# A change to a kernel

A Trainium2 kernel in raw Bass. Each change is traced through the code before it is run; then its result is given, and at the end why.

## The inputs

From the reference program:

~~~python
kernel_name = 'mk_conv_attn_hybrid_d2_conv_nhwc384_r4_0fae6f'
~~~

The reference program's inputs, by name, type and shape:

~~~text
x: float32 [8, 32, 32, 96]
L0_conv_qkv_w: float32 [96, 288]
L0_conv_qkv_b: float32 [288]
L0_conv_proj_w: float32 [96, 96]
L0_conv_proj_b: float32 [96]
L0_conv_rel_pos_h: float32 [63, 16]
L0_conv_rel_pos_w: float32 [63, 16]
L1_attn_w_attn: float32 [96, 288]
L1_attn_w_proj: float32 [96, 96]
L1_ffn_gate_w: float32 [96, 4]
L1_ffn_gate_b: float32 [4]
L1_ffn_w1: float32 [4, 96, 384]
L1_ffn_b1: float32 [4, 384]
L1_ffn_w2: float32 [4, 384, 96]
L1_ffn_b2: float32 [4, 96]
~~~

## The kernel

This version passes the check below. Parts that the changes do not touch are left out, as marked.

~~~python
from contextlib import ExitStack
import concourse.bass as bass
from concourse import mybir
F32 = mybir.dt.float32
F32R = mybir.dt.float32r
BF16 = mybir.dt.bfloat16
ALU = mybir.AluOpType
ACT = mybir.ActivationFunctionType
AX = mybir.AxisListType.X
B, HS, WS, C = 8, 32, 32, 96
T = HS * WS
NH, HD = 6, 16
P = 128
NT = T // P
HALF = 512
NC = T // HALF
PAIRS = NH // 2
NE, HID = 4, 384
HJ = HID // P
GROUP = C // 32
SCALE = HD ** -0.5
BIG = 1.0e30
WIN = 2 * HS - 1
QUARTERS, QROWS = 4, HS // 4
W_LO, MAX_ROW, W_HI, H_PARTS, QK_ROWS = 0, HS - 1, HS, 2 * HS, 2 * HS + 2 * QROWS
R_H_LO, R_W_LO, R_W_HI, R_H_HI = 0, HS, 2 * HS, 3 * HS
PAIR_LOADS = 16 * (2 * 3 + 1)
GN_EPS, LN_EPS, GATE_EPS = 1e-5, 1e-5, 1e-9
REL_STEP = 4
REL_FILLS = HS // (2 * REL_STEP)
ATT_FILLS = NH * NT
Q_SLOTS = (0, 0, 1, 1, 0, 2)
K_SLOTS = (0, 1, 0, 1, 2, 0)
# ... lines 34 to 39 stand in the diff
def max_steps(layer, heads):
    return [(h, t, kc) for h in heads for t in range(NT) for kc in range(NC) if max_cols(layer, t, kc)]
MAX_STEPS = {"attn0": max_steps(0, range(2, NH)), "attn1": max_steps(1, range(2, NH)), "lead": max_steps(0, range(2))}
PER_PAIR = [len(MAX_STEPS[s]) // (PAIRS - 1) for s in ("attn0", "attn1")]
TAIL = {0: 8, 1: 6}
def stream(layer, p, lead, first):
    later = [("attn0", f) for f in range(2 * PER_PAIR[0])]
    if layer:
        own = [("attn1", f) for f in range(2 * PER_PAIR[1])]
        later = own + [("lead", f) for f in range(len(MAX_STEPS["lead"]))] + later if lead else own
    ends = [0, PER_PAIR[1], 2 * PER_PAIR[1], 2 * PER_PAIR[1] + len(MAX_STEPS["lead"])] if layer else [0, PER_PAIR[0], 2 * PER_PAIR[0], 2 * PER_PAIR[0]]
    begin = ends[p] + TAIL[layer] if p else LEAD if layer else 0 if first else TAIL[1]
    return later[begin:ends[p + 1]], later[ends[p + 1]:ends[p + 1] + TAIL[layer]]
MAXES = [("max", i) for i in range(2 * NT)]
def seq(text):
    names = {"u": "up", "d": "down", "b": "back", "m": "max", "R": "rel", "H": "rhi", "L": "rlo", "v": "val0", "V": "val", "q": "qk"}
    return [(names.get(w.rstrip("0123456789"), w.rstrip("0123456789")), int(w.lstrip("abcdefghijklmnopqrstuvwxyzRHLV") or 0))
            for w in text.split()]
MIX = seq("gate gates u0 u1 R0 d0 H0 L0 H1 L1 v0 u2 d1 v1 ln den R1 u3 d2 u4 H2 L2 u5 res H3 d3 nrm L3 u6 d4 d5 tr R2 H4 L4 q0 q1 lev V0 "
          "d6 V1 H5 L5 u7 u8 R3 d7 H6 L6 H7 L7 u9 b0 d8 b1 u10 m0 m1 m2 m3 d9 m4 m5 m6 u11 m7 m8 m9 d10 m10 m11 b2 d11 m12 m13 m14 m15 b3 tmax")
def there(stage, kind):
    if stage in ("p_gn", "p_qkv0", "p_rel"):
        return kind == "first"
    if stage == "last_turn":
        return kind == "last"
    if stage in ("gn", "qkv0", "rel"):
        return kind in ("first", "second", "body")
    if stage in ("attn1", "turn", "norm", "a"):
        return kind != "first"
    return kind != "last"
def parts(kind):
    return [p for p in ("rel", "a", "next_mix") if there(p, kind)]
def part_of(what):
    return "a" if what[0] in ("up", "down", "back", "gate", "gates") else "rel" if what[0] in ("rel", "rhi", "rlo", "val0") else "next_mix"
def steps(stage, kind):
    return [x for x in MIX if part_of(x) in parts(kind)]
def fills(stage, kind):
    return [x for x in steps(stage, kind) if x[0] in ("up", "max", "tmax", "res", "tr", "qk", "val", "val0")]
def by_act(what):
    return what[0] in ("up", "tr", "tmax", "val", "val0")
_ATT = {"attn0": 1, "attn1": 1}
_PROJ = {"norm": 1, "next_mix": 1}
_DEN = {"turn": 1, "next_mix": 1}
_GN = {"p_gn": 1, "gn": 1}
_LEVELS = {"next_mix": 2}
_QKV0 = {"p_qkv0": 2, "qkv0": 2}
_NORMS = {**_GN, **_PROJ}
INCS = {
    "xt_in": {"gn": 16}, "x0_in": {"attn0": 16}, "out_done": {"a": 16},
    "gstat": _GN, "xnt_gn": _GN,
    "var_ready": _NORMS, "ln_var": _NORMS, "rs0": _NORMS,
    "t_full": {"p_qkv0": 4, "attn1": ATT_FILLS, "attn0": QKV_AT, "qkv0": 2,
               "attn0b": ATT_FILLS - QKV_AT, "rel": 2, "a": NE * HJ, "next_mix": 7 + 2 * NT},
# ... lines 93 to 99 stand in the diff
    "spill_q": {"p_qkv0": 96, "qkv0": 96, "next_mix": 64}, "spill_k": {"p_qkv0": 64, "qkv0": 64, "next_mix": 64},
    "qr_in": {"p_qkv0": 16, "qkv0": 16}, "ab_in": {"p_qkv0": 32, "qkv0": 32},
    "pair_a_in": {"attn0": 2 * PAIR_LOADS}, "pair_b_in": {"attn0": PAIR_LOADS},
    "turn_a_in": {"attn0": 16 * PAIRS}, "turn_b_in": {"attn0": 16 * PAIRS},
    "rel_lead_bf": {"p_rel": NH, "rel": NH}, "spill_rel": {"p_rel": 48, "rel": 48},
    "l1_in": {"next_mix": 32}, "l1_first": {"next_mix": 32},
    "rel_full": {"p_rel": 2 * REL_FILLS, "rel": 2 * REL_FILLS},
    "rel_free": {"p_rel": 2 * REL_FILLS, "rel": 2 * REL_FILLS},
    "rel_lead": {"p_rel": 4 * REL_FILLS, "rel": 4 * REL_FILLS},
    "rowmax": {"attn1": PAIRS - 1, "lead": 1, "attn0": PAIRS - 1},
    "negmax_in": {"attn1": 16 * (PAIRS - 1), "lead": 16, "attn0": 16 * (PAIRS - 1), "next_mix": 16},
    "p_used": {s: ATT_FILLS for s in _ATT},
    "h_used": {"a": NE * (HJ - 1)},
    "au_in": {s: 128 * PAIRS for s in _ATT},
    "lnl": _DEN, "il0": _DEN, "att_ready": _DEN, "xn_tok_ready": _PROJ,
    "gate_max_ready": {"a": 1}, "gate_exp_ready": {"a": 1},
    "pool_chain": {"turn": 4},
    "dve_chain": {"p_gn": 8, "gn": 8, "last_turn": 2, "norm": 8, "a": 12, "next_mix": 10},
}
for _r in "tsmy":
    INCS[f"{_r}_free"] = dict(INCS[f"{_r}_full"])
INCS["ta_free"] = {"p_qkv0": 2, "rel": 2, "a": NE * HJ, "next_mix": 4}
INCS["r_free"] = {"qkv0": 2}
INCS["t_free"] |= {"p_qkv0": 2, "qkv0": 0, "rel": 0, "a": 0, "next_mix": 3 + 2 * NT}
START = 2
def kind_of(it):
    if it is None:
        return "first"
    return "body" if not isinstance(it, int) else {0: "second", B - 2: "pre", B - 1: "last"}.get(it, "body")
def incs(sem, stage, kind):
    table = INCS[sem]
    if stage == "mix":
# ... lines 132 to 136 left out
    return before(sem, "mix", kind) + incs(sem, "mix", kind)
PER = {s: total(s, "body") for s in INCS}
def upto(sem, it, stage, n):
    kind = kind_of(it)
    here = START + before(sem, stage, kind) + n
    if it is None:
        return here
    here += total(sem, "first")
    if kind == "second":
        return here
    if kind == "last":
        return here + total(sem, "second") + (B - 3) * PER[sem] + total(sem, "pre")
    return it * PER[sem] + (total(sem, "second") - PER[sem] + here)
def att_t(layer, n):
    return ("attn0b", n - QKV_AT) if layer == 0 and n >= QKV_AT else (f"attn{layer}", n)
def att_m(layer, p):
    return ("attn1", p - 1) if layer else ("attn0", p - 1) if p else ("lead", 0)
def tile_at(layer, t):
    return t % NC * (NT // NC) + t // NC if layer else t
def next_layer0(it):
    return kind_of(it) in ("first", "second", "body")
def next_lead(it):
    return kind_of(it) != "last"
def t_slot(stage, n):
    return n % 2
def s_bank(stage, n):
    return n % 2
def q_from(layer, kt):
    return kt * P if layer else 0
def build(nc, x_tok, x_t, consts, hots, masks, w_qkv0, b_qkv0, w_p0, b_p0, rel_h, rel_w, w_qkv1, w_p1, gate_w, gate_b,
          w1, b1, w2, b2, out):
    with ExitStack() as ctx:
        def sb(name, shape, dt=F32):
            return ctx.enter_context(nc.sbuf_tensor(name, shape, dt))
        def ps(name, shape):
            return ctx.enter_context(nc.psum_tensor(name, shape, F32))
        sems = {n: ctx.enter_context(nc.semaphore(n)) for n in INCS}
        xt_in = sems["xt_in"]
        x0_in = sems["x0_in"]
        out_done = sems["out_done"]
        gstat = sems["gstat"]
        xnt_gn = sems["xnt_gn"]
        var_ready = sems["var_ready"]
        ln_var = sems["ln_var"]
        rs0 = sems["rs0"]
# ... lines 182 to 188 stand in the diff
        lvl3 = sems["lvl3"]
        pool_chain = sems["pool_chain"]
        lvl3_k1 = sems["lvl3_k1"]
        wide3 = sems["wide3"]
        lev_chain = sems["lev_chain"]
        pair_in = (sems["pair_a_in"], sems["pair_b_in"])
        turn_in = (sems["turn_a_in"], sems["turn_b_in"])
        rel_lead_bf, spill_rel = sems["rel_lead_bf"], sems["spill_rel"]
        spill_q = sems["spill_q"]
        spill_k = sems["spill_k"]
        qr_in = sems["qr_in"]
        ab_in = sems["ab_in"]
        l1_in = sems["l1_in"]
        l1_first = sems["l1_first"]
        rel_lead, rel_full, rel_free = sems["rel_lead"], sems["rel_full"], sems["rel_free"]
        rowmax = sems["rowmax"]
        gsum_full, gsum_free = sems["gsum_full"], sems["gsum_free"]
        negmax_in = sems["negmax_in"]
        p_used = sems["p_used"]
        ta_free = sems["ta_free"]
        h_used = sems["h_used"]
        au_in = sems["au_in"]
        lnl = sems["lnl"]
        il0 = sems["il0"]
        att_ready = sems["att_ready"]
        xn_tok_ready = sems["xn_tok_ready"]
        gate_max_ready = sems["gate_max_ready"]
        gate_exp_ready = sems["gate_exp_ready"]
        dve_chain = sems["dve_chain"]
        t_free, r_free = sems["t_free"], sems["r_free"]
        s_free = sems["s_free"]
        m_free = sems["m_free"]
        y_free = sems["y_free"]
        const_in = ctx.enter_context(nc.semaphore("const_in"))
        setup = ctx.enter_context(nc.semaphore("setup"))
        first_in = ctx.enter_context(nc.semaphore("first_in"))
        ones_set = ctx.enter_context(nc.semaphore("ones_set"))
        first_x = ctx.enter_context(nc.semaphore("first_x"))
        heads_set = ctx.enter_context(nc.semaphore("heads_set"))
        cst = sb("cst", [P, C_END])
        ident = cst[:, C_ID:C_ID + P]
        group = cst[0:C, C_GRP:C_GRP + C]
        ident_b = sb("ident_b", [P, P], BF16)
        mask_q = sb("mask_q", [P, P], BF16)
        mask_k = sb("mask_k", [P, P], BF16)
        wqkv = [sb("wqkv0", [C + 1, 3 * C]), sb("wqkv1", [C, 3 * C])]
        wp = [sb("wp0", [C + 1, C]), sb("wp1", [C, C])]
        gw = sb("gw", [C + 1, NE])
        w1s = sb("w1s", [C + 1, NE * HID])
        w2s = sb("w2s", [P, NE * HJ, C])
        b2s = sb("b2s", [C, NE])
        relt_h = sb("relt_h", [C, WIN], BF16)
        relt_w = sb("relt_w", [C, WS, WS], BF16)
        x0 = sb("x0", [P, NT, C])
# ... lines 243 to 248 stand in the diff
        split = sb("split", [C, 2, 3, T], BF16)
        qr = sb("qr", [C + 1, NH, T], BF16)
        kr = sb("kr", [C + 1, NH, T], BF16)
        qa = sb("qa", [P, NH, T], BF16)
        ka = sb("ka", [P, NH, T], BF16)
        qs = sb("qs", [P, 2, 2, 2, T], F32R)
        ks = sb("ks", [P, 2, 2, T], F32R)
        rel = qs[:, :, :, :, :].rearrange("p s c h t -> p (s c h) t")[:, 0:NH]
        qs_raw, ks_raw, rel_raw = qs[:, :, :, :, :].bitcast(F32), ks[:, :, :, :].bitcast(F32), rel.bitcast(F32)
        vs = [sb(f"v{l}", [P, NT, PAIRS, 3 * HD]) for l in (0, 1)]
        probs = sb("probs", [P, 4, T])
        raw_q, raw_k, rest_k = (kr[0:C, 2 * n:2 * n + 2, :].bitcast(F32).rearrange("p h t -> p (h t)") for n in range(3))
        raw_of, rest_of = (raw_q, raw_k), (xnt[0:C, :], rest_k)
        mx = [sb(f"mx{l}", [P, 2, 2 * NT, NC]) for l in (0, 1)]
        mrow = sb("mrow", [P, 2, 2, 2 * NT])
        negm = [sb("negr", [4 * NT, 2, P], F32R), sb("negb", [2 * NT, 2, P], BF16)]
        negm_raw = [negm[0][:, :, :].bitcast(F32), negm[1]]
        ot = sb("ot", [P, PAIRS, HALF])
        au = sb("au", [C, T])
        lb = sb("lb", [C, T])
        il = sb("il", [C, T])
        relf, relf_w, relr = (lb[:, n * WIN:(n + 1) * WIN] for n in range(3))
        rell = lb[:, 3 * WIN:3 * WIN + 32].bitcast(BF16)[:, 0:WIN]
        rell_w = lb[:, 256:256 + T // 2].bitcast(BF16).rearrange("c (a b) -> c a b", a=WS)
        att = sb("att", [C + 1, T])
        hbuf = probs
        yts = (xg[0:C, :], att[0:C, :])
        res_of = (au, il)
        relr_w = probs[0:C, 1, :].rearrange("c (a b) -> c a b", a=WS)
        copies = probs[0:C, 2:4, :].rearrange("c s t -> c (s t)")
        straight = copies.rearrange("c (a b) -> c a b", b=WIN + 1)[:, :, 0:WIN]
# ... lines 280 to 286 left out
        g4 = sb("g4", [P, 5, NT, NE])
        g16 = sb("g16", [P, 2, NT, NE, NE])
# ... lines 289 to 291 left out
        psOM = ps("psOM", [P, 2, HALF])
        psO, psM = psOM[:, 0, :], psOM[:, 1, :]
# ... lines 294 to 305 left out
        loads = [
# ... lines 307 to 309 left out
            (w1s[0:C, :].rearrange("c (e h) -> c e h", e=NE), w1.rearrange("e c h -> c e h")),
# ... lines 311 to 325 left out
        def _(sp):
# ... lines 327 to 397 left out
            def relative(it, st):
                sp.wait_ge(rel_free, upto("rel_free", it, st, incs("rel_free", st, kind_of(it))))
# ... lines 400 to 405 left out
            def slots1(it):
# ... lines 407 to 413 left out
                sp.wait_ge(rel_full, upto("rel_full", it, "mix", incs("rel_full", "mix", kind_of(it))))
# ... lines 415 to 426 left out
                for p in range(PAIRS):
                    if p + 1 < PAIRS and next_lead(it):
                        sp.wait_ge(negmax_in, upto("negmax_in", it, "attn1", 16 * (p + 1)))
                        load_pair(p)
                    gather(it, 1, p)
            def attention0(it, row):
                sp.wait_ge(t_free, upto("t_free", it, "attn0", 0))
                sp.dma_start(x0[:, :, :], x_tok[row]).then_inc(x0_in, 16)
                turn_quarter(it, 0, 0)
                turn_quarter(it, 0, 1)
                st, n = att_t(0, 2 * NT - 1)
                sp.wait_ge(t_full, upto("t_full", it, st, n + 1))
                load_copy(2, 0)
                gather(it, 0, 0)
                turn_quarter(it, 1, 0)
                load_keys(2)
                turn_quarter(it, 1, 1)
                load_copy(2, 1)
                if next_layer0(it):
                    spill_levels(it, "qkv0")
                gather(it, 0, 1)
                turn_quarter(it, 2, 0)
                turn_quarter(it, 2, 1)
                if next_layer0(it):
                    levels_back(it, "qkv0")
                    sp.wait_ge(pair_in[0], upto("pair_a_in", it, "attn0", 2 * PAIR_LOADS))
                    spill_wide(it, "qkv0")
                gather(it, 0, 2)
                if next_layer0(it):
                    operands0()
                slots1(it)
# ... lines 458 to 464 stand in the diff
            spill_levels(None, "p_qkv0")
            levels_back(None, "p_qkv0")
            spill_wide(None, "p_qkv0")
            operands0()
            relative(None, "p_rel")
            spilled(None, "p_rel")
            load_pair(0)
            load_pair(1)
            attention0(None, 0)
            attention1(0)
            attention0(0, 1)
            store(0, 0)
            for it in range(1, B - 2):
                attention1(it)
                attention0(it, it + 1)
                store(it, it)
            attention1(B - 2)
            attention0(B - 2, B - 1)
            store(B - 2, B - 2)
            attention1(B - 1)
            store(B - 1, B - 1)
            sp.wait_ge(out_done, START + 16 * B)
            sp.wait_ge(xt_in, START + 16 * (B - 1))
        @block.tensor
        def _(pe):
            mm = nc.tensor.matmul
            def take_t(it, stage, n):
                pe.wait_ge(t_free, upto("t_free", it, stage, n - 1))
                return psT[:, t_slot(stage, n), :]
            def take_mixed(it, stage, what):
                all_fills = fills(stage, kind_of(it))
# ... lines 496 to 516 left out
            def bias(it, stage, g):
                q_cols = qr[0:C, :, :].rearrange("c h (a b) -> c h a b", b=WS)
                o = psOM[:, :, :].rearrange("p b f -> p (b f)")
# ... lines 520 to 559 left out
            def attention(it, layer):
# ... lines 561 to 582 left out
                def values(p, kt):
                    if kt == 0:
                        if layer == 1 and p == 0:
                            pe.wait_ge(y_free, upto("y_free", it, st, 0))
# ... lines 587 to 609 left out
                for p in range(PAIRS):
# ... lines 611 to 630 left out
                    for kt in range(NT):
# ... lines 632 to 645 left out
                        elif kt == NT - 2 and lead:
                            transpose_max(it, 0, 0)
                        if layer == 0 and p == PAIRS - 1 and it is not None:
                            if kt == 1:
                                res_norm(it)
                            elif kt == NT - 2:
# ... lines 652 to 686 left out
            def gate_scores(it):
                pe.wait_ge(s_free, upto("s_free", it, "mix", 0))
                pe.wait_ge(m_free, upto("m_free", it, "mix", 0))
                for t in range(NT):
                    last = mm(psM[:, t * NE:(t + 1) * NE], xf[:, t * P:(t + 1) * P], gw[:, :], start=True, stop=True)
# ... lines 692 to 701 left out
            def down(it, stage, n):
# ... lines 703 to 705 left out
                fs = fills(stage, kind_of(it))
                written = len([f for f in fs[:fs.index(("up", n)) + 1] if by_act(f)])
                pe.wait_ge(ta_free, upto("ta_free", it, stage, written))
                for c in range(NC):
# ... lines 710 to 713 left out
                    elif c == NC - 1:
                        last.then_inc(h_used, 1)
            def back(it, stage, x):
                i = x
                pe.wait_ge(s_free, upto("s_free", it, stage, 2 * i + 2))
                pe.wait_ge(y_free, upto("y_free", it, stage, i))
                if i == 0:
                    pe.wait_ge(m_free, upto("m_free", it, stage, 1))
                    pe.wait_ge(o_free, upto("o_free", it, stage, 0))
                    pe.wait_ge(rel_free, upto("rel_free", it, stage, incs("rel_free", stage, kind_of(it))))
                for t in range(NT):
                    last = mm(psOM[:, t // 4, (t % 4) * C:(t % 4 + 1) * C], yts[x % 2][:, t * P:(t + 1) * P],
                              ident[0:C, 0:C], is_transpose=True, start=True, stop=True)
                last.then_inc(y_full, 1)
# ... lines 728 to 741 left out
            def mix(it):
                for what, n in steps("mix", kind_of(it)):
                    if what == "gate":
                        gate_scores(it)
                    elif what == "val0":
                        val(0, take_mixed(it, "mix", (what, n)), n)
                    elif what == "rel":
                        if n == 0:
                            pe.wait_ge(qr_in, upto("qr_in", it, "mix", 0))
                            pe.wait_ge(o_free, upto("o_free", it, "mix", 0))
                            pe.wait_ge(gate_max_ready, upto("gate_max_ready", it, "mix", incs("gate_max_ready", "mix", kind_of(it))))
                        bias(it, "mix", n)
                    elif what == "up":
                        up(it, "mix", n)
                    elif what == "down":
                        down(it, "mix", n)
                    elif what == "back":
                        back(it, "mix", n)
                    elif what == "res":
                        res(it, "mix", n)
                    elif what == "tr":
                        tr(it, "mix", n)
                    elif what == "qk":
                        if n == 0:
                            fs = fills("mix", kind_of(it))
# ... lines 767 to 769 left out
                    elif what == "val":
                        val(1, take_mixed(it, "mix", ("val", n)), n)
                    elif what == "max":
# ... lines 773 to 775 left out
                    elif what == "tmax":
                        first_rows(it, "mix")
            def first_rows(it, st):
                fs = fills(st, kind_of(it))
                reduced = len([f for f in fs[:fs.index(("max", 2 * NT - 1)) + 1] if not by_act(f)])
                pe.wait_ge(t_free, upto("t_free", it, st, reduced))
                o = take_mixed(it, st, ("tmax", 0))
# ... lines 783 to 831 left out
        def rel_views(dst, rows, columns, g, u):
            j = 2 * HS * u
            o = psOM[j:j + 2 * HS, :, :].rearrange("p b (i r) -> p (b i) r", r=256)[:, :, 0:NH * HS]
# ... lines 835 to 840 left out
        def _(act):
            A = nc.scalar.activation
            def rstd_guess(it, stage, v, lnv, y):
                act.wait_ge(var_ready, upto("var_ready", it, stage, 1))
                A(lnv, v, ACT.Ln).then_inc(ln_var, 1)
                act.wait_ge(ln_var, upto("ln_var", it, stage, 1))
                A(y, lnv, ACT.Exp, scale=-0.5).then_inc(rs0, 1)
            def exp_table():
                nc.scalar.preload_act_table_set("natural_log_exp_and_others")
            def keep_qk(it, stage, s):
# ... lines 851 to 854 left out
                A(raw_of[s], psT[0:C, t_slot(stage, s), :], ACT.Copy,
                  scale=(1.0, SCALE)[s]).then_inc(r_free if stage == "qkv0" else t_free, 1)
            def levels_a(it, stage, s):
                n = fills(stage, kind_of(it)).index(("qk", s))
# ... lines 859 to 862 left out
                A(split[:, s, 0, :], psT[0:C, t_slot(stage, n), :], ACT.Copy, scale=(1.0, SCALE)[s]).then_inc(lvl1, 1)
            def keep_values(it, stage, layer, b):
                n = 2 + b if stage == "p_qkv0" else fills(stage, kind_of(it)).index(("val" if layer else "val0", b))
                act.wait_ge(t_full, upto("t_full", it, stage, n + 1))
                pairs = vs[layer][:, 4 * b:4 * b + 4].rearrange("p t g (s d) -> p (t g) s d", d=HD)
                A(pairs[:, :, 0:3:2], psT[:, t_slot(stage, n), 0:4 * C].rearrange("p (g s d) -> p g s d", s=2, d=HD),
                  ACT.Copy).then_inc(ta_free, 1)
            def levels_b(it, stage, s):
                fs = fills(stage, kind_of(it))
                freed = len([f for f in fs[:fs.index(("qk", s)) + 1] if not by_act(f)])
                act.wait_ge(t_free, upto("t_free", it, stage, freed))
                A(split[:, s, 1, :], res_of[s][0:C, :], ACT.Copy).then_inc(lvl2, 1)
            def neg_max(it, layer, p):
# ... lines 876 to 878 left out
                A(negm[layer][:, p % 2, :], psM[0:(4 - 2 * layer) * NT, 0:P], ACT.Copy, scale=-1.0).then_inc(m_free, 1)
# ... lines 880 to 887 left out
            def first_negated(it, st):
                fs = fills(st, kind_of(it))
                fill = fs.index(("tmax", 0))
                act.wait_ge(t_full, upto("t_full", it, st, fill + 1))
                act.wait_ge(negmax_in, upto("negmax_in", it, st, 0))
                A(negm[1][:, 0, :], psT[0:2 * NT, t_slot(st, fill), 0:P], ACT.Copy, scale=-1.0).then_inc(ta_free, 1)
# ... lines 894 to 896 left out
            def attention(it, layer):
                st = f"attn{layer}"
                def evacuate(p):
# ... lines 900 to 903 left out
                    A(ot[:, p, :], psO, ACT.Copy).then_inc(o_free, 1)
                if layer == 1:
                    exp_table()
                for p in range(PAIRS):
                    next_q = layer == 0 and next_layer0(it)
                    for kt in range(NT):
                        for hh in range(2):
# ... lines 911 to 915 left out
                            A(probs[:, n % 4, q0:T], psT[:, t_slot(ts, m), q0:T], ACT.Exp).then_inc(t_free, 1)
# ... lines 917 to 923 left out
                        elif kt == NT - 2 and layer == 1 and next_lead(it):
# ... lines 925 to 932 left out
            def den(it, stage):
                act.wait_ge(au_in, upto("au_in", it, stage, 0))
                act.wait_ge(lvl3, upto("lvl3", it, stage, 0))
                A(il[:, :], lb[:, :], ACT.Ln).then_inc(lnl, 1)
                act.wait_ge(lnl, upto("lnl", it, stage, 1))
                A(il[:, :], il[:, :], ACT.Exp, scale=-1.0).then_inc(il0, 1)
            def rel_high(it, stage, k):
                g, u = divmod(k, 2)
                if k == 0:
                    act.wait_ge(spill_q, upto("spill_q", it, stage, 0))
                    act.wait_ge(spill_k, upto("spill_k", it, stage, 0))
                act.wait_ge(rel_full, upto("rel_full", it, stage, k + 1))
                rows, cols = rel_views(rel, R_H_HI, R_W_HI, g, u)
                A(rows[0], rows[1], ACT.Copy).then_inc(rel_lead, 1)
                A(cols[0], cols[1], ACT.Copy).then_inc(rel_lead, 1)
            def tr(it, stage, layer):
                n = fills(stage, kind_of(it)).index(("tr", layer))
                act.wait_ge(t_full, upto("t_full", it, stage, n + 1))
                A(xnt[0:C, :], psT[0:C, t_slot(stage, n), :], ACT.Copy).then_inc(ta_free, 1)
            def gelu(it, stage, n):
                fill = fills(stage, kind_of(it)).index(("up", n))
                used = n - 4
                done = used // HJ
                if done >= 0 and used % HJ == HJ - 1:
                    act.wait_ge(s_full, upto("s_full", it, stage, 2 * (done + 1)))
                elif done >= 0:
                    act.wait_ge(h_used, upto("h_used", it, stage, (HJ - 1) * done + used % HJ + 1))
                act.wait_ge(t_full, upto("t_full", it, stage, fill + 1))
                A(hbuf[:, n % 4, :], psT[:, t_slot(stage, fill), :], ACT.Gelu).then_inc(ta_free, 1)
            def expert_out(it, stage, x):
                i = x
                act.wait_ge(y_full, upto("y_full", it, stage, max(i - 1, 0)))
                for c in range(NC):
# ... lines 966 to 973 stand in the diff
                    elif what == "val0":
                        keep_values(it, "mix", 0, n)
                    elif what == "rhi":
# ... lines 977 to 982 stand in the diff
                        expert_out(it, "mix", n // HJ)
                    elif what == "ln":
                        exp_table()
                        den(it, "mix")
                    elif what == "nrm":
                        exp_table()
                        rstd_guess(it, "mix", sm[:, 5, :], sm[:, 6, :], sm[:, 7, :])
                    elif what == "tr":
                        tr(it, "mix", n)
                    elif what == "qk":
                        levels_a(it, "mix", n)
                    elif what == "val":
                        keep_values(it, "mix", 1, n)
                    elif what == "lev":
                        for s in range(2):
                            levels_b(it, "mix", s)
            exp_table()
            act.wait_ge(first_in, 16 * len(first_loads))
            out_rows, in_rows = head_rows(0)
            for s in range(2):
                last = A(out_rows[:, s], in_rows[:, s], ACT.Copy)
            last.then_inc(heads_set, 1)
            rstd_guess(None, "p_gn", gm[:, 3:4], gm[:, 4:5], gm[:, 5:6])
            for s in range(2):
                keep_qk(None, "p_qkv0", s)
            for b in range(2):
                keep_values(None, "p_qkv0", 0, b)
            rstd_guess(None, "gn", gm[:, 3:4], gm[:, 4:5], gm[:, 5:6])
            act.wait_ge(const_in, 16 * len(loads))
            act.wait_ge(setup, n_setup)
            act.wait_ge(ones_set, n_ones)
# ... lines 1014 to 1033 left out
        def _(pool):
            def level3(it):
                pool.wait_ge(lvl2, upto("lvl2", it, "mix", 1))
                nc.gpsimd.tensor_tensor(split[:, 0, 2, :], res_of[0][0:C, :], split[:, 0, 1, :],
                                        ALU.subtract).then_inc(lvl3, 1)
                pool.wait_ge(lvl3, upto("lvl3", it, "mix", 1))
            def operand_parts(it, stage):
                g, links = nc.gpsimd, [0]
                def link(ins):
                    links[0] += 1
                    ins.then_inc(lev_chain, 1)
                    pool.wait_ge(lev_chain, upto("lev_chain", it, stage, links[0]))
                for s in range(2):
                    if stage == "qkv0":
                        pool.wait_ge(r_free, upto("r_free", it, stage, s + 1))
                    else:
                        pool.wait_ge(t_free, upto("t_free", it, stage, s + 1))
                    link(g.tensor_copy(split[:, s, 0, :], raw_of[s]))
                    link(g.tensor_tensor(rest_of[s], raw_of[s], split[:, s, 0, :], ALU.subtract))
                    last = g.tensor_copy(split[:, s, 1, :], rest_of[s])
                    if s == 0:
                        link(last)
                        last = g.tensor_tensor(split[:, 0, 2, :], rest_of[0], split[:, 0, 1, :], ALU.subtract)
                    last.then_inc(lvl3, 1)
                pool.wait_ge(lvl3, upto("lvl3", it, stage, 2))
                for s in range(2):
                    high, low = rest_of[s].bitcast(F32R), raw_of[s].bitcast(F32R)
                    link(g.tensor_copy(high, raw_of[s]))
                    g.tensor_tensor(low, raw_of[s], rest_of[s], ALU.subtract).then_inc(wide3, 1)
                    pool.wait_ge(wide3, upto("wide3", it, stage, s + 1))
                assert links[0] == incs("lev_chain", stage, kind_of(it)), links
            def lead_rows(it, stage):
                pool.wait_ge(rel_lead, upto("rel_lead", it, stage, incs("rel_lead", stage, kind_of(it))))
                pool.wait_ge(s_full, upto("s_full", it, "lead" if it is None else "mix", 0))
# ... lines 1068 to 1073 stand in the diff
                g.tensor_tensor(lb[:, :], lb[:, :], il[:, :], ALU.mult).then_inc(pool_chain, 1)
                pool.wait_ge(pool_chain, upto("pool_chain", it, "turn", 1))
                g.tensor_tensor(lb[:, :], lb[:, :], il[:, :], ALU.mult).then_inc(pool_chain, 1)
                g.tensor_tensor(att[0:C, :], il[:, :], il[:, :], ALU.add).then_inc(pool_chain, 1)
                pool.wait_ge(pool_chain, upto("pool_chain", it, "turn", 3))
                g.tensor_tensor(il[:, :], att[0:C, :], lb[:, :], ALU.subtract).then_inc(pool_chain, 1)
                pool.wait_ge(pool_chain, upto("pool_chain", it, "turn", 4))
                g.tensor_tensor(att[0:C, :], il[:, :], au[:, :], ALU.mult).then_inc(att_ready, 1)
            nc.gpsimd.memset(il[0:WS, :], 1.0).then_inc(ones_set, 1)
            nc.gpsimd.memset(il[WS:2 * WS, :], 0.0).then_inc(ones_set, 1)
            for ones in (xg[C:C + 1, :], xnt[C:C + 1, :], xf[C:C + 1, :], att[C:C + 1, :], kr[C:C + 1, :, :]):
                nc.gpsimd.memset(ones, 1.0).then_inc(ones_set, 1)
            pool.wait_ge(ones_set, n_ones - 1)
            nc.gpsimd.memset(qs_raw[:, 1, 1], 0.0).then_inc(ones_set, 1)
            operand_parts(None, "p_qkv0")
            lead_rows(None, "p_rel")
            operand_parts(None, "qkv0")
            level3(None)
            lead_rows(None, "mix")
            den(0)
# ... lines 1094 to 1106 stand in the diff
            done = [0]
            def ready(ins):
                done[0] += 1
                ins.then_inc(setup, 1)
                dve.wait_ge(setup, done[0])
            def constants():
                dve.wait_ge(const_in, 16 * len(loads))
                dve.wait_ge(first_in, 16 * len(first_loads))
                hot = au[0:2 * HS, :]
                ready(V.tensor_copy(straight, relf_w.unsqueeze(1).to_broadcast([C, WS, WIN])))
                ready(V.tensor_tensor(relr_w, skewed, skewed[:, :, WS - 1:WS].to_broadcast([C, WS, WS]), ALU.subtract))
                for left, lead, rest, out in ((relf, rell, relr, relt_h[:, :]), (relr_w, rell_w, relr_w, relt_w[:, :, :])):
                    ready(V.tensor_copy(lead, left))
                    ready(V.scalar_tensor_tensor(out=rest, in0=lead, scalar=cst[0:C, C_S1:C_S1 + 1], in1=left,
                                                 op0=ALU.mult, op1=ALU.add))
                    ready(V.tensor_copy(lead, rest))
                    ready(V.scalar_tensor_tensor(out=out, in0=lead, scalar=cst[0:C, C_S2:C_S2 + 1], in1=rest,
                                                 op0=ALU.mult, op1=ALU.add))
                for h in range(NH):
                    ready(V.tensor_copy(ka[64:128, h, :], hot))
                for slot in range(2):
                    for h in range(2):
                        ready(V.tensor_copy(ks[0:QK_ROWS, slot, h, :], il[0:QK_ROWS, :]))
                out_rows, in_rows = head_rows(1)
                for s in range(2):
                    ready(V.tensor_copy(out_rows[:, s], in_rows[:, s]))
                ready(V.tensor_copy(ident_b[:, :], ident))
                ready(V.tensor_copy(mask_q[:, :], probs[:, 0, 0:P]))
                ready(V.tensor_copy(mask_k[:, :], probs[:, 0, P:2 * P]))
                for v in vs:
                    ready(V.memset(v[:, :, :, HD:2 * HD], 1.0))
                ready(V.memset(mx[0][:, :, :, :], -BIG))
# ... lines 1139 to 1148 left out
            def newton(it, stage, v, y, tmp, out):
# ... lines 1150 to 1152 left out
                link(it, stage, V.tensor_scalar(tmp, tmp, -0.5, 1.5, ALU.mult, ALU.add))
                link(it, stage, V.tensor_tensor(out, y, tmp, ALU.mult))
            def group_stats(it, st):
# ... lines 1156 to 1168 left out
                V.scalar_tensor_tensor(out=gst[:, 1:2], in0=gsm[:, 5:6], scalar=4.0 / T, in1=gsm[:, 4:5],
                                       op0=ALU.mult, op1=ALU.add).then_inc(gstat, 1)
            def group_var(it, st):
# ... lines 1172 to 1176 left out
                V.tensor_scalar(gm[:, 3:4], gm[:, 2:3], -1.0, GN_EPS, ALU.mult, ALU.add).then_inc(var_ready, 1)
# ... lines 1178 to 1181 left out
            def residual(it, stage, s):
                n = fills(stage, kind_of(it)).index(("qk", s))
# ... lines 1184 to 1207 left out
            def res(it, st, layer):
                old, new = ((x0, x1), (x1, x2))[layer]
                new_b, old_b = (x[:, :, :].rearrange("p (b t) c -> p b (t c)", b=NC) for x in (new, old))
                if layer == 0:
                    dve.wait_ge(x0_in, upto("x0_in", it, st, 0))
                    n = fills(st, kind_of(it)).index(("res", layer))
                    dve.wait_ge(t_full, upto("t_full", it, st, n + 1))
                    o = psT[:, t_slot(st, n), :].rearrange("p (b r) -> p b r", b=NC)[:, :, 0:4 * C]
                    V.tensor_tensor(new_b, o, old_b, ALU.add).then_inc(t_free, 1)
                    freed = len([f for f in fills(st, kind_of(it))[:n + 1] if not by_act(f)])
                    dve.wait_ge(t_free, upto("t_free", it, st, freed))
                else:
                    dve.wait_ge(out_done, upto("out_done", it, st, 0))
                    for b in range(NC):
                        dve.wait_ge(s_full, upto("s_full", it, st, b + 1))
                        V.tensor_tensor(new_b[:, b], psS[:, b, 0:4 * C], old_b[:, b], ALU.add).then_inc(s_free, 1)
# ... lines 1224 to 1228 left out
                V.tensor_tensor(sm[:, 0, :], me, mo, ALU.add)
                V.tensor_tensor(sm[:, 1, :], me, mo, ALU.subtract)
                link(it, st, V.tensor_tensor(sm[:, 2, :], ve, vo, ALU.add))
# ... lines 1232 to 1234 left out
                link(it, st, V.scalar_tensor_tensor(out=sm[:, 4, :], in0=sm[:, 2, :], scalar=1.0 / C, in1=sm[:, 3, :],
                                                op0=ALU.mult, op1=ALU.add))
                V.tensor_scalar(sm[:, 5, :], sm[:, 4, :], LN_EPS, None, ALU.add).then_inc(var_ready, 1)
            def nrm(it, st, layer):
                new = (x1, x2)[layer]
# ... lines 1240 to 1244 left out
            def gate_max(it):
                st = "mix"
                dve.wait_ge(m_full, upto("m_full", it, st, 1))
                s = psM[:, 0:NT * NE].rearrange("p (t x) -> p t x", x=NE)
                def over(row):
                    return row.unsqueeze(2).to_broadcast([P, NT, NE])
                link(it, st, V.reduce_max(gden[:, 0, :], s, AX))
                V.tensor_tensor(g4[:, 0], s, over(gden[:, 0, :]), ALU.subtract).then_inc(gate_max_ready, 1)
            def gates(it):
                st = "mix"
                def over(row):
                    return row.unsqueeze(2).to_broadcast([P, NT, NE])
                dve.wait_ge(gate_exp_ready, upto("gate_exp_ready", it, st, 1))
                link(it, st, V.reduce_sum(gden[:, 1, :], g4[:, 1], AX))
                link(it, st, V.reciprocal(gden[:, 2, :], gden[:, 1, :]))
                link(it, st, V.tensor_tensor(g4[:, 2], g4[:, 1], over(gden[:, 2, :]), ALU.mult))
                shape = [P, NT, NE, NE]
                mine = g4[:, 2].unsqueeze(3).to_broadcast(shape)
                other = g4[:, 2].unsqueeze(2).to_broadcast(shape)
                V.tensor_tensor(g16[:, 0], other, mine, ALU.is_gt)
                link(it, st, V.tensor_tensor(g16[:, 1], other, mine, ALU.is_equal))
                tie = cst[:, C_TIE:C_TIE + NE * NE].rearrange("p (i j) -> p i j", j=NE).unsqueeze(1).to_broadcast(shape)
                link(it, st, V.tensor_tensor(g16[:, 1], g16[:, 1], tie, ALU.mult))
                link(it, st, V.tensor_tensor(g16[:, 0], g16[:, 0], g16[:, 1], ALU.add))
                link(it, st, V.reduce_sum(g4[:, 3], g16[:, 0], AX))
                link(it, st, V.scalar_tensor_tensor(out=g4[:, 4], in0=g4[:, 3], scalar=1.5, in1=g4[:, 2],
                                                op0=ALU.is_lt, op1=ALU.mult))
                link(it, st, V.reduce_sum(gden[:, 0, :], g4[:, 4], AX))
                link(it, st, V.tensor_scalar(gden[:, 1, :], gden[:, 0, :], GATE_EPS, None, ALU.add))
                link(it, st, V.reciprocal(gden[:, 2, :], gden[:, 1, :]))
                V.tensor_tensor(g4[:, 0], g4[:, 4], over(gden[:, 2, :]), ALU.mult).then_inc(m_free, 1)
            def first_maxima(it, st, n):
                fill = fills(st, kind_of(it)).index(("max", n))
                cols = (n % NT + 1) * P
                if n == 0:
                    dve.wait_ge(m_full, upto("m_full", it, st, 0))
                dve.wait_ge(t_full, upto("t_full", it, st, fill + 1))
                V.reduce_max(mrow[:, 0, 0, n:n + 1], psT[:, t_slot(st, fill), 0:cols], AX).then_inc(t_free, 1)
            def expert_add(it, stage, x):
                i = x
                dve.wait_ge(y_full, upto("y_full", it, stage, i + 1))
                dve.wait_ge(y_free, upto("y_free", it, stage, i))
                for t in range(NT):
                    y = psOM[:, t // 4, (t % 4) * C:(t % 4 + 1) * C]
                    ins = V.scalar_tensor_tensor(out=x2[:, t, :], in0=y, scalar=g4[:, 0, t, x:x + 1],
                                                 in1=x2[:, t, :], op0=ALU.mult, op1=ALU.add)
                ins.then_inc(y_free, 1)
            def norm(it):
                res(it, "norm", 1)
                nrm(it, "norm", 1)
                for b in range(NC):
                    dve.wait_ge(s_full, upto("s_full", it, "norm", 2 + b + 1))
                    V.tensor_copy(xf[0:C, b * HALF:(b + 1) * HALF], psS[0:C, b, :]).then_inc(s_free, 1)
            def rel_low(it, stage, k):
                g, u = divmod(k, 2)
                views = zip(rel_views(rel, R_H_HI, R_W_HI, g, u), rel_views(rel, R_H_LO, R_W_LO, g, u))
                for i, (lead, rest) in enumerate(views):
                    dve.wait_ge(rel_lead, upto("rel_lead", it, stage, 2 * k + i + 1))
                    ins = V.tensor_tensor(rest[0], rest[1], lead[0].bitcast(F32), ALU.subtract)
                ins.then_inc(rel_free, 1)
            def mix(it):
                st = "mix"
                for what, n in steps(st, kind_of(it)):
                    if what == "gate":
                        gate_max(it)
                    elif what == "gates":
                        gates(it)
# ... lines 1312 to 1318 stand in the diff
                    elif what == "res":
                        res(it, st, n)
                    elif what == "nrm":
                        nrm(it, st, n)
                    elif what == "qk":
                        residual(it, st, n)
                    elif what == "lev":
                        dve.wait_ge(lvl2, upto("lvl2", it, st, 2))
                        V.tensor_tensor(split[:, 1, 2, :], res_of[1][0:C, :], split[:, 1, 1, :],
                                        ALU.subtract).then_inc(lvl3_k1, 1)
                    elif what == "max":
                        first_maxima(it, st, n)
            def attention1(it):
                per = PER_PAIR[1]
                maxima(it, "attn1", range(per))
                if next_layer0(it):
                    group_stats(it, "gn")
                    maxima(it, "attn1", range(per, per + 12))
                    group_var(it, "gn")
                    maxima(it, "attn1", range(per + 12, 2 * per))
                    group_norm(it, "gn")
                else:
                    maxima(it, "attn1", range(per, 2 * per))
                if next_lead(it):
                    maxima(it, "lead", range(len(MAX_STEPS["lead"])))
            def attention0(it):
                maxima(it, "attn0", range(2 * PER_PAIR[0]))
            group_stats(None, "p_gn")
            group_var(None, "p_gn")
            group_norm(None, "p_gn")
            constants()
# ... lines 1350 to 1374 left out
            for (it, stage), n in count.items():
                assert incs("dve_chain", stage, kind_of(it)) == n, (stage, it, n)
def _constants(np):
# ... lines 1378 to 1382 left out
    x = np.arange(NE)
    c[:, C_TIE:C_TIE + NE * NE] = (x[None, :] < x[:, None]).reshape(1, -1)
# ... lines 1385 to 1424 left out
~~~

## The check

Each version is built for the chip and then run in the instruction-level simulator with its race detector on. The run must end, and the outputs must be finite and agree with the reference within bounds. A version can fail by a data race, a semaphore race, a deadlock, NaN or inf, wrong values, a read of memory that it has not written, or a refusal by the build. The simulator fills memory that was never written with NaN and refuses most reads of bytes that still belong to an earlier tile.

## Change 1, to the kernel above

~~~diff
--- before.py
+++ after.py
@@ -34,6 +34,7 @@
 C_ID, C_GRP, C_TIE, C_S1, C_S2, C_END = 0, 128, 224, 240, 241, 242
 STAGES = ("p_gn", "p_qkv0", "gn", "attn1", "p_rel", "lead", "turn", "last_turn", "attn0", "qkv0", "attn0b", "norm", "mix")
 LEAD = 6
+BY_DVE = 2
 QKV_AT = 2 * NT + 2
 def max_cols(layer, t, kc):
     return max(0, min(HALF, (t + 1) * P - kc * HALF)) if layer else HALF
@@ -93,7 +94,7 @@
     "s_full": {**{s: len(m) for s, m in MAX_STEPS.items()}, "norm": 4, "a": 2 * NE},
     "m_full": {"attn1": PAIRS - 1, "lead": 1, "attn0": PAIRS - 1, "a": 1},
     "gsum_full": _GN, "gsum_free": _GN,
-    "y_full": {"a": NE},
+    "y_full": {"a": NE}, "y_add": {"a": NE - BY_DVE},
     "o_free": {s: PAIRS for s in _ATT},
     "lvl1": _LEVELS, "lvl2": _LEVELS, "lvl3": {"p_qkv0": 2, "qkv0": 2, "next_mix": 1},
     "lvl3_k1": {"next_mix": 1}, "wide3": _QKV0, "lev_chain": {"p_qkv0": 7, "qkv0": 7},
@@ -182,7 +183,7 @@
         t_full = sems["t_full"]
         s_full = sems["s_full"]
         m_full = sems["m_full"]
-        y_full = sems["y_full"]
+        y_full, y_add = sems["y_full"], sems["y_add"]
         o_free = sems["o_free"]
         lvl1 = sems["lvl1"]
         lvl2 = sems["lvl2"]
@@ -243,6 +244,7 @@
         x1 = sb("x1", [P, NT, C])
         x2 = sb("x2", [P, NT, C])
         xn_tok = sb("xn_tok", [P, NT, C])
+        gated = sb("gated", [P, NT, C])
         xnt = sb("xnt", [C + 1, T])
         xg = sb("xg", [C + 1, T])
         xf = sb("xf", [C + 1, T])
@@ -458,7 +460,7 @@
                 if next_layer0(it):
                     relative(it, "mix")
             def store(it, row):
-                sp.wait_ge(y_free, upto("y_free", it, "mix", NE))
+                sp.wait_ge(y_add, upto("y_add", it, "mix", NE - BY_DVE))
                 sp.dma_start(out[row], x2[:, :, :]).then_inc(out_done, 16)
             sp.wait_ge(ta_free, upto("ta_free", None, "p_qkv0", 2))
             load_x(1)
@@ -966,8 +968,16 @@
                     act.wait_ge(s_full, upto("s_full", it, stage, 2 * i + c + 1))
                     A(yts[x % 2][:, c * HALF:(c + 1) * HALF], psS[0:C, c, :], ACT.Identity,
                       bias=b2s[:, x:x + 1]).then_inc(s_free, 1)
+            def expert_scale(it, stage, x):
+                act.wait_ge(y_full, upto("y_full", it, stage, x + 1))
+                act.wait_ge(y_add, upto("y_add", it, stage, x - BY_DVE))
+                for t in range(NT):
+                    y = psOM[:, t // 4, (t % 4) * C:(t % 4 + 1) * C]
+                    last = A(gated[:, t, :], y, ACT.Identity, scale=g4[:, 0, t, x:x + 1])
+                last.then_inc(y_free, 1)
             def mix(it):
-                for what, n in steps("mix", kind_of(it)):
+                mine = steps("mix", kind_of(it))
+                for what, n in mine:
                     if what == "gate":
                         act.wait_ge(gate_max_ready, upto("gate_max_ready", it, "mix", 1))
                         A(g4[:, 1], g4[:, 0], ACT.Exp).then_inc(gate_exp_ready, 1)
@@ -977,6 +987,9 @@
                         rel_high(it, "mix", n)
                     elif what == "tmax":
                         first_negated(it, "mix")
+                        expert_scale(it, "mix", NE - 1)
+                    elif what == "back" and n >= BY_DVE and not (n == NE - 1 and ("tmax", 0) in mine):
+                        expert_scale(it, "mix", n)
                     elif what == "up":
                         gelu(it, "mix", n)
                     elif what == "down" and n % HJ == HJ - 1:
@@ -1068,6 +1081,11 @@
                 for h in range(NH):
                     nc.gpsimd.tensor_copy(qa[R_W_HI:P, h, :], rel_raw[R_W_HI:P, h, :]).then_inc(rel_lead_bf, 1)
                 pool.wait_ge(rel_lead_bf, upto("rel_lead_bf", it, stage, NH))
+            def expert_adds(it):
+                for x in range(BY_DVE, NE):
+                    pool.wait_ge(y_free, upto("y_free", it, "mix", x + 1))
+                    nc.gpsimd.tensor_tensor(x2[:, :, :], x2[:, :, :], gated[:, :, :], ALU.add).then_inc(y_add, 1)
+                    pool.wait_ge(y_add, upto("y_add", it, "mix", x + 1 - BY_DVE))
             def den(it):
                 g = nc.gpsimd
                 pool.wait_ge(il0, upto("il0", it, "turn", 1))
@@ -1094,13 +1112,17 @@
             operand_parts(0, "qkv0")
             level3(0)
             lead_rows(0, "mix")
+            expert_adds(0)
             for it in range(1, B - 2):
                 den(it)
                 operand_parts(it, "qkv0")
                 level3(it)
                 lead_rows(it, "mix")
+                expert_adds(it)
             den(B - 2)
             level3(B - 2)
+            expert_adds(B - 2)
+            expert_adds(B - 1)
         @block.vector
         def _(dve):
             V = nc.vector
@@ -1312,7 +1334,7 @@
                         dve.wait_ge(m_free, upto("m_free", it, st, 1))
                     elif what == "rlo":
                         rel_low(it, st, n)
-                    elif what == "back":
+                    elif what == "back" and n < BY_DVE:
                         expert_add(it, st, n)
                     elif what == "den":
                         den(it, st)
~~~

### Trace

1. The diff, hunk by hunk.
 - Adds the constant `BY_DVE = 2`.
 - `INCS` gains `"y_add": {"a": NE - BY_DVE}`, 2 increments in part "a". `y_full` stays at 4, and `y_free` copies it.
 - Unpacks the new semaphore `y_add`.
 - New SBUF tensor `gated`, `[P, NT, C]` fp32.
 - `store` waits on `y_add` instead of `y_free`.
 - ScalarE gains `expert_scale`: it reads psOM and `g4[:, 0]`, writes `gated` and increments `y_free`.
 - ScalarE `mix` calls it in the `tmax` branch and in a new `back` branch.
 - GpSimd gains `expert_adds` (`x2 += gated`, increments `y_add`), called for it = 0 to B-1.
 - VectorE `back` is limited to n < 2.

2. Space and operand legality. `gated` takes 8*96*4 = 3072 bytes per partition; the full total cannot be formed from the printed lines. ScalarE reads PSUM and writes SBUF with a `[P, 1]` scale, which the Trainium skill lists as legal. The GpSimd add has SBUF operands only (`x2`, `gated`), so the rule that GpSimd cannot touch PSUM holds.

3. Is `x2` ordered between VectorE and GpSimd in a body trip? VectorE adds x = 0 and 1 and raises `y_free` to base+2. PE `back(2)` has `pe.wait_ge(y_free, ... i)`, base+2, and then increments `y_full` to base+3. ScalarE waits on `y_full` x+1 = 3, writes `gated`, and its last activation raises `y_free` to base+3. GpSimd waits on `y_free` x+1 = 3. The chain from VectorE's second add to GpSimd's first is unbroken.

4. Can `gated` be overwritten before it is added? For x = 3, ScalarE waits on `y_add` 3-2 = 1, which GpSimd's add for x = 2 gives. For x = 2 of the next iteration the wait is for 0 in this one, meaning all earlier adds. `store` waits on `y_add` 2, the last add. The next write of `x2`, in `res` layer 1, waits on `out_done`. These close.

5. Does `g4[:, 0]` reach ScalarE, and is it safe from the next rewrite? `gates` ends with the write of `g4[:, 0]` and `m_free`. PE `back(0)` waits on `m_free` 1, and `y_full` carries that order onward. The next `gate_max` needs PE's later `gate_scores`. PE's layer-1 `values` first waits on `y_free` with n = 0, so the previous ScalarE reads are covered.

6. A body trip of the step order near the end: `u11 m7 m8 m9 d10 m10 m11 b2 d11 m12..m15 b3 tmax`. ScalarE runs gelu(11), then expert_scale(2) at b2, expert_out(3) at d11, nothing at b3 (since `("tmax", 0) in mine`), then first_negated and expert_scale(3). PE `back(2)` needs `s_free` 6, given by expert_out(2) at d8, and `y_free` 2, given by VectorE at b1. PE `back(3)` needs `s_free` 8 from expert_out(3) and `y_free` 3 from expert_scale(2). PE issues back(3) before tmax, so both of ScalarE's inputs come. No cycle in a body trip.

7. The last trip. For kind "last", `there("next_mix", "last")` is false, since `return kind != "last"`, so no tmax is in `mine`, and b3 reaches the `back` branch. The call happens exactly once. GpSimd's `expert_adds(B - 1)` matches it.

8. The first trip, it = None. Does the `tmax` branch run where no expert exists? `kind_of(None)` is "first". `there("a", "first")` is false by `if stage in ("attn1", "turn", "norm", "a"): return kind != "first"`. `there("next_mix", "first")` is true. So `parts("first")` is rel and next_mix. `part_of(("tmax", 0))` falls through to "next_mix". Therefore `steps("mix", "first")` contains `("tmax", 0)` and no `back` step.

9. Does ScalarE run `mix(None)`? The call stands in the left-out lines after `act.wait_ge(setup, n_setup)`. The printed lines require its work: GpSimd's `level3(None)` waits on `lvl2` at `upto("lvl2", None, "mix", 1)`, and the printed caller of `levels_b`, which increments it, is ScalarE's `mix` at "lev". INCS also puts `negmax_in` and `lvl1` in next_mix, counted for kind "first". So the prologue goes through this dispatcher.

10. The values there. In the `tmax` branch, after `first_negated(None, "mix")`, `expert_scale(None, "mix", 3)` is issued with no test on `it`. Its first line waits on `y_full` at `upto("y_full", None, "mix", 4)`. With it None this returns START + before + 4. `y_full` has only the entry "a", absent in "first", so before is 0 and the threshold is 2 + 0 + 4 = 6. The second wait is on `y_add` at START + 1 = 3, also with no producer yet.

11. Could `y_full` reach 6 while ScalarE stands there? Its increments are in PE `back`, first met in `mix(0)`; the printed GpSimd adds also begin with `expert_adds(0)`. PE must first pass attention1(0), whose score tiles in psT are freed by ScalarE's `A(probs..., ACT.Exp).then_inc(t_free, 1)`, and whose values read `probs`. Those activations stand after the blocked wait in ScalarE's program order. The Trainium skill calls ScalarE's queue strict FIFO, so nothing passes it. With two psT slots, PE stops within the first score fills of attention1(0). `y_full` stays at START = 2.

12. Do other engines escape? SP, VectorE and GpSimd then wait in turn on semaphores of attention 0; `den(0)` on GpSimd waits on `il0`, which ScalarE gives only in `mix(0)`. Nothing else printed increments `y_full`. The cycle is ScalarE waits for PE's back(3), PE waits for ScalarE's exponentials.

13. Weighing. Body and last trips are ordered by `y_full`, `y_free` and `y_add`, and no race shows. The prologue's extra `expert_scale(None, "mix", 3)` blocks on every schedule, before any output. The only unseen line is the prologue call itself, whose effect the `lvl2` wait demands. The forecast is a deadlock in the prologue.

Verdict before the run: it deadlocks (chance of passing: 4 in 100).

### Result

The version deadlocked.

~~~text
DeadlockException: Deadlock detected!
simulate(): machine quiescent with 47 timeline(s) still parked — deadlock:
  core 0 I-11912: parked on SemWait { wait: SyncWait { sync_type: semaphore, id: 113, ant_name: Some("y_full"), wait_mode: sem_ge_imm, wait_value: Some(6), wait_reg: None }, receive_overhead_ns: 4 }
  core 0 I-15644: parked on SemWait { wait: SyncWait { sync_type: semaphore, id: 143, ant_name: Some("il0"), wait_mode: sem_ge_imm, wait_value: Some(4), wait_reg: None }, receive_overhead_ns: 35 }
  core 0 I-16456: parked on SemWait { wait: SyncWait { sync_type: semaphore, id: 109, ant_name: Some("s_full"), wait_mode: sem_ge_imm, wait_value: Some(108), wait_reg: None }, receive_overhead_ns: 7 }
[cut]
~~~

## Trying a fix

Steps 8 to 11 found it: the message's `y_full` wait for 6 is the threshold of `expert_scale(None, "mix", 3)`. The `il0` wait for 4 is `den(0)` in step 12. The `tmax` branch must require `("back", NE - 1)` in `mine`; the message is cut.

~~~diff
--- before.py
+++ after.py
@@ -988,5 +988,6 @@
                     elif what == "tmax":
                         first_negated(it, "mix")
-                        expert_scale(it, "mix", NE - 1)
+                        if ("back", NE - 1) in mine:
+                            expert_scale(it, "mix", NE - 1)
                     elif what == "back" and n >= BY_DVE and not (n == NE - 1 and ("tmax", 0) in mine):
                         expert_scale(it, "mix", n)
~~~

The first trip has `tmax` but no `back`, so ScalarE now leaves the prologue without the wait. Trips with both still scale expert 3 once, after `first_negated`, and the last trip uses the `back` branch; no count changes. The remaining risk is a fault that the early deadlock hid: a psOM access in left-out attention lines. The printed chains through `y_full`, `y_free` and `y_add` close, so a pass is likely. Chance of passing: 88 in 100.

The patched version passed the check.

The pass confirms the guard: ScalarE leaves the prologue and all trips end with agreeing values in the simulator (not run on a chip). It does not test the guard on a shorter schedule or another `BY_DVE`. The patch cures the fault and gives up nothing: the scaling on ScalarE and the adds on GpSimd stay. No second place needs mending, since `expert_adds` starts at iteration 0.

## Why change 1 failed

The deciding rule comes from the code: a wait needs a producer that does not itself need the wait to end. Before the change, the `tmax` branch ran only `first_negated`, whose printed waits are for the `tmax` fill and for `negmax_in` loads from before the mix, both there in kind "first"; expert work hung on `up`, `down` and `back`, which kind "first" lacks. The Trainium skill calls ScalarE's queue strict FIFO, so a chip would hang too (not run).

The trace in hindsight. The forecast was right, by the right cause. Steps 8 and 10 decided it: "tmax" without "back" in the first mix, and threshold 6, which the message confirms.

Step 12 is false in "`il0`, which ScalarE gives only in `mix(0)`". `_DEN` counts an `il0` increment in "turn" as well as in "next_mix". The parked value 4 is the "turn" increment, 2 + 1 + 1, due before the mix of iteration 0; the one in `mix(0)` would be 5. It is missing anyway, since ScalarE is stuck earlier.

Step 13 is false in "The only unseen line is the prologue call itself": the order of ScalarE's and PE's later calls, on which step 11 rests, stands in left-out lines too.

Step 9 rested on the left-out call of ScalarE's `mix(None)`. The parked value 6 alone does not settle that doubt, since `expert_scale(0, "mix", 3)` would wait for 6 too; the "turn" increment of `il0` still missing points to the prologue. The patched version settles it: it changes only a mix that has "tmax" and no "back", which only kind "first" has, and it passed. That pass also supports the rest of the ordering in steps 3 to 7, in the simulator alone.

To carry over. When work is hung on a step of a shared schedule, list the steps for every iteration kind, the prologue included, and check that every increment its wait counts comes, in that list or earlier, from work that does not itself need the wait to end.
